# A change to a kernel

A Trainium2 kernel in raw Bass. Each change is traced through the code before it is run; then its result is given, and at the end why.

## The inputs

The reference program's inputs, by name, type and shape:

~~~text
x: float32 [6250, 256]
src: int32 [206250]
dst: int32 [206250]
L0_gnn_W: float32 [256, 256]
L0_gnn_att_src: float32 [4, 64]
L0_gnn_att_dst: float32 [4, 64]
L0_gnn_bias: float32 [256]
L0_ffn_ln_w: float32 [256]
L0_ffn_ln_b: float32 [256]
L0_ffn_W: float32 [256, 256]
L0_ffn_b: float32 [256]
~~~

## The kernel

This version passes the check below. Parts that the changes do not touch are left out, as marked.

~~~python
import itertools
import concourse.bass as bass
from concourse import mybir
from contextlib import ExitStack
F32 = mybir.dt.float32
I32 = mybir.dt.int32
I16 = mybir.dt.int16
U32 = mybir.dt.uint32
U16 = mybir.dt.uint16
BF16 = mybir.dt.bfloat16
ALU = mybir.AluOpType
ACT = mybir.ActivationFunctionType
AX = mybir.AxisListType
N, C, H, HID = 6250, 256, 4, 64
E_IN = 206250
P = 128
NT = -(-N // P)
# ... lines 18 to 20 left out
assert FULL == P - 1
HR = HID + 1
SUMS = H * HR
ROW = SUMS + H
T = 13
# ... lines 26 to 29 left out
assert 0 < E_LAST <= CW
R = 4
TURNS = STEPS // R
assert TURNS * R == STEPS
L = T + 1
# ... lines 35 to 38 left out
assert NSB * SB == EPAD and NSB == 4 * P and CW == 4 * SB
NS = NT + 1
BATCH = [0, 2, 5, *range(10, NS + 1, 5)]
assert BATCH[-1] == NS
RL = 14
QT = 7
NQ = NT // QT
assert NQ * QT == NT
NEG = -1.0e30
SLOPE = 0.2
EPS = 1e-5
PAD_DST = 8191
ITERS = 30
# ... lines 52 to 73 stand in the diff
    seen, of = [0] * ring, []
    for q, m in enumerate(marks):
# ... lines 76 to 151 stand in the diff
    def add(self, ins):
        self.n += 1
        return ins.then_inc(self.sem, 1)
    def mark(self):
        return self.base + self.n
    def wait(self, mark=None):
        self.eng.wait_ge(self.sem, self.reg + (self.mark() if mark is None else mark))
def turns(eng, count, body, chain=None, written=1):
    for i in range(written):
        start = chain.n if chain else 0
        body(i)
    if written == count:
# ... lines 164 to 167 left out
    with eng.Fori(written, count) as i:
# ... lines 169 to 171 left out
    if chain:
        assert chain.n == per
        chain.base, chain.n, chain.reg = chain.base + per * (count - written), 0, 0
# ... lines 175 to 179 left out
def schedule(stages, ring):
    def body(i):
        for u in range(ring):
            for stage, lag in stages:
                at = back(i, u, lag, ring)
                if at:
                    stage(*at)
    return body
def drain(stages, ring, steps):
    for extra in range(max(lag for _, lag in stages)):
        for stage, lag in stages:
            if lag > extra:
                k = steps + extra - lag
                stage(k // ring, k % ring)
def part_tiles(b):
    return b * QT, (b + 1) * QT
def wait_count(eng, sem, count):
    if isinstance(count, int) and count <= 0:
        return
    eng.wait_ge(sem, count)
def node_rows(ap, t0, t1):
    pieces = []
    for p0, p1 in ((0, FULL // 16 * 16), (FULL // 16 * 16, FULL)):
        pieces.append((p0, p1, t0, t1, ap[p0 * NT:p1 * NT, :].rearrange("(p i) c -> p i c", i=NT)[:, t0:t1, :]))
    n = min(max(REST - t0, 0), t1 - t0)
    if n:
        pieces.append((FULL, P, t0, t0 + n, ap[FULL * NT + t0:FULL * NT + t0 + n, :].rearrange("(a i) c -> a i c", a=1)))
    return pieces
def build(nc, x, src, dst, gW, att_src, att_dst, gbias, ln_w, ln_b, fW, fb, out):
    dram = dict(
# ... lines 210 to 216 left out
    with ExitStack() as ctx:
        sb = lambda name, shape, dt=F32: ctx.enter_context(nc.sbuf_tensor(name, shape, dt))
        sem = lambda name: ctx.enter_context(nc.semaphore(name))
        res = dict(
            ident=sb("ident", [P, P]),
            ones=sb("ones", [P, P]),
            X=sb("X", [P, NT, C]),
# ... lines 224 to 235 left out
            WT=sb("WT", [P, 2, C]),
            b100=sb("b100", [P, C]),
        )
        *attend, s_merged = attention(nc, sem, res, dram, x, src, dst, gW, att_src, att_dst, gbias, ln_w, ln_b, fW, fb)
        iterate = scan_ffn(nc, sem, res, dram, out, s_merged)
        with nc.Block() as block:
            @block.sync
            def _(sp):
                attend[0](sp)
                iterate[0](sp)
            @block.gpsimd
            def _(pool):
                attend[1](pool)
                iterate[1](pool)
            @block.scalar
            def _(act):
                attend[2](act)
                iterate[2](act)
            @block.vector
            def _(dve):
                attend[3](dve)
                iterate[3](dve)
            @block.tensor
            def _(pe):
                attend[4](pe)
                iterate[4](pe)
def attention(nc, sem, res, dram, x, src, dst, gW, att_src, att_dst, gbias, ln_w, ln_b, fW, fb):
    ident, ones, X, mv, rstd, ve = (res[n] for n in ("ident", "ones", "X", "mv", "rstd", "ve"))
# ... lines 264 to 269 left out
    assert ZR * P == EPAD + NODES
    with ExitStack() as ctx:
# ... lines 272 to 277 left out
        assert R == 4
        early = G[:, 0:2, :, :].rearrange("p r t f -> p (r t f)")
        HROW = 2 * QT * ROW
        assert HROW + RL * SB // 2 <= 2 * T * ROW
        hrow = early[:, 0:HROW].rearrange("p (a t f) -> p a t f", a=2, t=QT)
        LR = early[:, HROW:HROW + RL * SB // 2].bitcast(I16).rearrange("p (a c) -> p a c", a=RL)
        assert CW * H <= 2 * T * ROW
# ... lines 285 to 291 left out
        part = sb("part", [P, 1])
# ... lines 293 to 297 left out
        first = sb("first", [P, 1])
# ... lines 299 to 312 left out
        RS = sb("RS", [P, 2, H, HR, T])
        flat, flat1 = (RS[:, n, :, :, :].rearrange("p h f t -> p (h f t)") for n in range(2))
        assert CW + JB * 512 // 2 + 4 * P + C <= SUMS * T
# ... lines 316 to 318 left out
        gbb = flat1[:, SUMS * T - C:SUMS * T]
        ends = [0, *itertools.accumulate((2 * C, 2 * WID, 2 * WID, 2 * C, 4 * C))]
# ... lines 321 to 336 left out
        last_row, fixed, earlier = (spare[:, 4 * H * P + n * ROW:4 * H * P + (n + 1) * ROW] for n in range(3))
# ... lines 338 to 349 left out
        psum = ctx.enter_context(nc.psum_tensor("psum", [P, 8 * 512], F32))
        bank = [psum[:, i * 512:(i + 1) * 512] for i in range(8)]
# ... lines 352 to 356 left out
        ps_m, ps_w = psum[:, 0:SUMS * T].rearrange("p (h f t) -> p h f t", h=H, t=T), bank[7][:, 0:H * L]
# ... lines 358 to 426 left out
        def gathered(eng, k):
            for q in range(FLY):
                eng.wait_ge(s_g[q], 16 * (((k + 1) * T - q + FLY - 1) // FLY))
        def sync_prepare(sp):
# ... lines 431 to 451 left out
            for b in range(NQ):
                sp.wait_ge(s_hrow, (b + 1) * QT)
# ... lines 454 to 470 left out
        def scalar_prepare(act):
# ... lines 472 to 485 left out
            def copy_x(t):
# ... lines 487 to 489 left out
                nc.scalar.activation(xT[:, t % 2, :, :], ps_xt[t % 2][:, 0:C].rearrange("p (k n) -> p k n", k=2),
                                     ACT.Copy).then_inc(s_xtc, 1)
            def logits(t):
                act.wait_ge(s_h, t + 1)
                act.wait_ge(s_rstd, t + 1)
                nc.scalar.activation(adsum[:, t, :], ps_h[t % HB][:, ROW:WID], ACT.Copy, scale=rstd[:, t:t + 1]).then_inc(s_adsum, 1)
# ... lines 496 to 499 left out
            for i0, i1 in zip(BATCH, BATCH[1:]):
                for i in range(i0, i1):
                    count_blocks(i)
                act.wait_ge(s_sign, i1)
                nc.scalar.activation(cidx[:, i0:i1], sign1[:, i0:i1], ACT.Copy, scale=0.5, bias=NSB / 2).then_inc(s_cidx, 1)
# ... lines 505 to 509 left out
        def scalar_attend(act):
# ... lines 511 to 536 left out
            for h in range(H):
                wait_count(act, s_fill, h - 1)
                nc.scalar.activation(ps_fill[h % 2], raw[:, :, h], ACT.Copy).then_inc(s_head, 1)
# ... lines 540 to 550 left out
            nc.scalar.activation(tail[:, :], G[:, R - 1, T - 1, :], ACT.Copy).then_inc(s_tail, 1)
        def gpsimd_prepare(pool):
# ... lines 553 to 566 left out
            g.memset(nullrow[:, SUMS:ROW], NEG).then_inc(s_pads, 1)
            ch.add(g.memset(half_neg[:, :], -0.5))
            def find_row(i):
                if i in BATCH:
                    pool.wait_ge(s_cidx, BATCH.index(i) + 1)
# ... lines 572 to 578 left out
            def root(b):
# ... lines 580 to 582 left out
                g.tensor_tensor(rstd[:, t0:t1], ve[:, t0:t1], half_neg[:, t0:t1], ALU.pow).then_inc(s_rstd, QT)
# ... lines 584 to 615 left out
        def vector_prepare(dve):
# ... lines 617 to 668 left out
            def stats(t):
# ... lines 670 to 672 left out
                ins = v.bn_stats(bst[:, t, :], X[:, t, :])
# ... lines 674 to 682 left out
            def rows(t):
# ... lines 684 to 687 left out
                v.scalar_tensor_tensor(out=hrow[:, b % 2, t % QT, :], in0=ps_h[t % HB][:, 0:ROW], scalar=rstd[:, t:t + 1],
                                       in1=brow[:, :], op0=ALU.mult, op1=ALU.add).then_inc(s_hrow, 1)
# ... lines 690 to 696 left out
            LAG = 40
# ... lines 698 to 727 left out
            v.tensor_scalar(ZC[:, :], KEEP[:, :], -1.0, -NEG, ALU.add, ALU.mult).then_inc(s_init, 1)
# ... lines 729 to 762 left out
            for h in range(H):
                dve.wait_ge(s_head, h + 1)
                v.tensor_tensor_scan(AD[:, h, :], KEEP[:, :], ps_fill[h % 2], 0.0, ALU.mult, ALU.add).then_inc(s_fill, 1)
        def vector_attend(dve):
# ... lines 767 to 802 left out
            def messages(k):
# ... lines 804 to 810 left out
                done["msg"] = ch.mark()
            def carry_in(k):
                ch.wait(done["msg"])
                dve.wait_ge(s_sums, H * k)
                for h in range(H):
                    first = ps_m[:, h, :, 0:1]
                    last = v.scalar_tensor_tensor(out=first, in0=RS[:, (k - 1) % 2, h, :, T - 1:T], scalar=decay[:, k % R, h:h + 1],
                                                  in1=first, op0=ALU.mult, op1=ALU.add)
                ch.add(last)
                done["msg"] = ch.mark()
            def sums_of(k, h):
# ... lines 822 to 824 left out
                v.tensor_tensor_scan(RS[:, k % 2, h, :, :].rearrange("p f t -> p (f t)"), keep[:, k % 2, :, :].rearrange("p f t -> p (f t)"),
                                     ps_m[:, h, :, :].rearrange("p f t -> p (f t)"), 0.0, ALU.mult, ALU.add).then_inc(s_sums, 1)
            for k in range(STEPS):
# ... lines 828 to 831 left out
                for h, stage in enumerate((logit_leaky, max_forward, max_backward, below_max)):
                    stage(k)
# ... lines 834 to 840 left out
        def tensor_prepare(pe):
# ... lines 842 to 849 left out
            def transposes(t):
                if t % QT == 0:
                    pe.wait_ge(s_x[t // QT], 48 if t < REST else 32)
                if t >= 2:
                    pe.wait_ge(s_xtc, t - 1)
                for k in range(2):
                    last = nc.tensor.transpose(ps_xt[t % 2][:, k * P:(k + 1) * P], X[:, t, k * P:(k + 1) * P], ident[:, :])
# ... lines 857 to 873 left out
            for a in range(2):
                for k in range(2):
                    nc.tensor.transpose(ps_xt[a][:, k * P:(k + 1) * P], fWr[:, k, a * P:(a + 1) * P], ident[:, :])
# ... lines 877 to 888 left out
        def scalar_fix(act):
# ... lines 890 to 892 left out
            nc.scalar.activation(twT.rearrange("p h q -> p (h q)"), ps_twT, ACT.Copy).then_inc(s_twc, 1)
            act.wait_ge(s_ediff, 1)
            nc.scalar.activation(escale, ediff, ACT.Exp).then_inc(s_escale, 1)
        def tensor_fix(pe):
# ... lines 897 to 899 left out
            for h in range(H):
                last = nc.tensor.transpose(ps_twT[:, h * P:(h + 1) * P], tw[:, h, :], ident[:, :])
            last.then_inc(s_twT, 1)
            pe.wait_ge(s_twc, 1)
            for h in range(H):
                last = nc.tensor.matmul(ps_tsum[:, h * HR:(h + 1) * HR], twT[:, h, :], tail[:, h * HR:(h + 1) * HR],
                                        start=True, stop=True)
            last.then_inc(s_tsum, 1)
        def vector_fix(dve):
            ch = Chain(dve, s_dfix)
            v = nc.vector
            heads = lambda ap: ap[:, 0:SUMS].rearrange("p (h f) -> p h f", h=H)
            dve.wait_ge(s_tail, 1)
            for h in range(H):
                last = v.tensor_scalar(tdiag[:, h, :], ident[:, :], tail[:, SUMS + h:SUMS + h + 1], None, ALU.mult)
            last.then_inc(s_tdiag, 1)
            dve.wait_ge(s_trow, 1)
            ch.add(v.tensor_tensor(tm, ps_trow.rearrange("p (h q) -> p h q", h=H),
                                   maskneg[:, :].unsqueeze(1).to_broadcast([P, H, P]), ALU.add))
# ... lines 919 to 921 left out
            v.tensor_tensor(tm, tm, tmax.unsqueeze(2).to_broadcast([P, H, P]), ALU.subtract).then_inc(s_tlog, 1)
            dve.wait_ge(s_e1, 16)
            ch.add(v.tensor_tensor(emax, tmax, last_row[:, SUMS:ROW], ALU.max))
            ch.wait()
            v.tensor_tensor(ediff[:, 0, :], last_row[:, SUMS:ROW], emax, ALU.subtract)
            v.tensor_tensor(ediff[:, 1, :], tmax, emax, ALU.subtract).then_inc(s_ediff, 1)
            v.tensor_copy(fixed[:, SUMS:ROW], emax)
            dve.wait_ge(s_escale, 1)
            v.tensor_tensor(heads(fixed), heads(last_row), escale[:, 0, :].unsqueeze(2).to_broadcast([P, H, HR]), ALU.mult)
            dve.wait_ge(s_tsum, 1)
            ch.add(v.tensor_tensor(heads(earlier), heads(ps_tsum), escale[:, 1, :].unsqueeze(2).to_broadcast([P, H, HR]), ALU.mult))
            ch.wait()
            v.tensor_tensor(fixed[:, 0:SUMS], fixed[:, 0:SUMS], earlier[:, 0:SUMS], ALU.add).then_inc(s_fixed, 1)
        def sync(sp):
            sync_prepare(sp)
            with nc.allow_non_contiguous_dma(reason="a step's indices of each partition"):
# ... lines 938 to 960 left out
def scan_ffn(nc, sem, res, dram, out, s_merged):
    ident, mv, rstd, nmr, ve, bst, half_neg = (res[n] for n in ("ident", "mv", "rstd", "nmr", "ve", "bst", "half_neg"))
    X, WT, b100, eself, end_idx = (res[n] for n in ("X", "WT", "b100", "eself", "end_idx"))
    haug, sums = dram["haug"], dram["sums"]
    with ExitStack() as ctx:
        sb = lambda name, shape, dt=F32: ctx.enter_context(nc.sbuf_tensor(name, shape, dt))
        Hs = sb("Hs", [P, NT, C])
        own = sb("own", [P, 2, QT, ROW])
        S = sb("S", [P, 2, QT, ROW])
        th, h1, hs = (sb(n, [P, RT, CH * C]) for n in ("th", "h1", "hs"))
        h2, h2T = (sb(n, [P, RX, CH * C]) for n in ("h2", "h2T"))
        turned = nc.dram_tensor("turned", (RX, P, 2 * CH * C), U16).ap()
        nmax = sb("nmax", [P, 2, QT, H])
        below = sb("below", [P, 2, 2, QT, H])
        share = sb("share", [P, 2, 2, QT, H])
        den = sb("den", [P, 2, QT, H])
        part = sb("partw", [P, 2, 2, QT, H])
        cst = sb("cst", [P, RV, CH, 9])
        cmv = sb("cmv", [P, RV, CH, 2])
# ... lines 980 to 989 stand in the diff
        s_share = sem("s_share")
# ... lines 991 to 996 stand in the diff
        s_added = sem("s_added")
        s_x1var = sem("s_x1var")
        s_x1root = sem("s_x1root")
        s_norm = sem("s_norm")
        s_aff = sem("s_aff")
        s_tanh = sem("s_tanh")
        s_add = sem("s_add")
        s_silu = sem("s_silu")
        s_ve = sem("s_ve")
        s_r = sem("s_r")
        s_xp = sem("s_xp")
        s_h2T = sem("s_h2T")
        s_prod = sem("s_prod")
        s_dffn = sem("s_dffn")
        s_bn = sem("s_bn")
        s_pffn = sem("s_pffn")
        s_split = sem("s_split")
        s_sent = [sem(f"s_sent{n}") for n in range(RT)]
        s_turned = [sem(f"s_turned{n}") for n in range(RX)]
        s_fin = sem("s_fin")
        s_out = sem("s_out")
# ... lines 1018 to 1051 stand in the diff
            sp.wait_ge(s_merged, 16)
            for b in range(FRONT + 2):
# ... lines 1054 to 1075 stand in the diff
            ch = Chain(pool, s_pffn)
            g = nc.gpsimd
# ... lines 1078 to 1085 stand in the diff
            def roots(b):
                t0, t1 = FT[b:b + 2]
                pool.wait_ge(s_x1var, b + 1)
# ... lines 1089 to 1104 stand in the diff
            for b in range(FRONT):
                for i in range(FT[b + 1] - FT[b]):
                    end_row(b, i)
            for b in range(2):
                roots(b)
                for q in (2 * b, 2 * b + 1):
                    add(At(q))
            for q in range(4):
                root(At(q), 1)
# ... lines 1114 to 1133 stand in the diff
                n = FT[b + 1] - FT[b]
                nc.scalar.activation(share[:, b % 2, :, 0:n, :], below[:, b % 2, :, 0:n, :], ACT.Exp).then_inc(s_share, 1)
            def own_tile(b, i):
                if i == 0:
                    act.wait_ge(s_own[b], 16)
                    act.wait_ge(s_part, b + 1)
                for h in range(H):
                    o = own[:, b % 2, i, h * HR:h * HR + HID]
                    last = nc.scalar.activation(o, o, ACT.Copy, scale=part[:, b % 2, 1, i, h:h + 1])
                return last
            def normalise(b, i):
                t = FT[b] + i
                if i == 0:
                    act.wait_ge(s_x1root, b + 1)
                last = nc.scalar.activation(Hs[:, t, :], X[:, t, :], ACT.Identity,
                                            scale=rstd[:, t:t + 1], bias=nmr[:, t:t + 1])
                if t % CH or t == NT - 1:
                    last.then_inc(s_norm, 1)
            def front_own(b):
                for i in range(OWN_ACT[b]):
                    last = own_tile(b, i)
                last.then_inc(s_ownw, 1)
            def front_rows(b):
                for i in range(FT[b + 1] - FT[b]):
# ... lines 1158 to 1180 stand in the diff
                n = q.w * C
# ... lines 1182 to 1189 stand in the diff
                shares(b)
                front_own(b)
            front_rows(0)
            tanh(At(0))
            tanh(At(1))
            shares(2)
            silu(At(0))
            silu(At(1))
            front_own(2)
            front_rows(1)
            tanh(At(2))
            tanh(At(3))
            copy_t(At(0))
            copy_t(At(1))
            silu(At(2))
            silu(At(3))
            copy_t(At(2))
            copy_t(At(3))
# ... lines 1208 to 1233 stand in the diff
            v = nc.vector
            ch.add(v.memset(cst[:, :, :, 6:8], 0.0))
            ch.add(v.memset(cst[:, :, :, 8:9], C * EPS))
            ch.wait()
            def shares(b):
                t0, t1 = FT[b:b + 2]
                i, n = b % 2, t1 - t0
                for q in range(FLY):
                    dve.wait_ge(s_S[q], 16 * ((t1 - q + FLY - 1) // FLY))
                ch.add(v.tensor_tensor(nmax[:, i, 0:n, :], S[:, i, 0:n, SUMS:ROW], eself[:, t0:t1, :], ALU.max))
                ch.wait()
                v.tensor_tensor(below[:, i, 0, 0:n, :], S[:, i, 0:n, SUMS:ROW], nmax[:, i, 0:n, :], ALU.subtract)
                v.tensor_tensor(below[:, i, 1, 0:n, :], eself[:, t0:t1, :], nmax[:, i, 0:n, :], ALU.subtract).then_inc(s_below, 1)
            def norms(b):
                i, n = b % 2, FT[b + 1] - FT[b]
                d = den[:, i, 0:n, :]
                dve.wait_ge(s_share, b + 1)
                ch.add(v.tensor_tensor(d, S[:, i, 0:n, HID:SUMS:HR], share[:, i, 0, 0:n, :], ALU.mult))
                ch.wait()
                ch.add(v.tensor_tensor(d, d, share[:, i, 1, 0:n, :], ALU.add))
# ... lines 1254 to 1256 left out
                v.tensor_tensor(part[:, i, :, 0:n, :], share[:, i, :, 0:n, :], d.unsqueeze(1).to_broadcast([P, 2, n, H]),
                                ALU.mult).then_inc(s_part, 1)
            def tile_heads(ap, width):
                return ap[:, :, 0:H * width].rearrange("p t (h f) -> p t h f", h=H)[:, :, :, 0:HID]
            def weighted(to, rows, b, a, i0, i1):
                return v.tensor_tensor(tile_heads(to, HID if a == 0 else HR), tile_heads(rows, HR),
                                       part[:, b % 2, a, i0:i1, :].unsqueeze(3).to_broadcast([P, i1 - i0, H, HID]), ALU.mult)
            def gathered(b, i0, i1):
                return weighted(Hs[:, FT[b] + i0:FT[b] + i1, :], S[:, b % 2, i0:i1, :], b, 0, i0, i1)
# ... lines 1266 to 1274 stand in the diff
            def spread(b, i):
                return v.bn_stats(bst[:, FT[b] + i, :], X[:, FT[b] + i, :])
            def means(b):
                t0, t1 = FT[b:b + 2]
                for t in range(t0, t1):
                    last = v.bn_aggr(mv[:, t, :], bst[:, t, :])
                ch.add(last)
                ch.wait()
                v.tensor_scalar(nmean[:, t0:t1], mv[:, t0:t1, 0], -1.0, None, ALU.mult)
                v.tensor_scalar(ve[:, t0:t1], mv[:, t0:t1, 1], EPS, 1.0 / (HS * HS), ALU.add, ALU.mult).then_inc(s_x1var, 1)
            def all_added(b):
                n = FT[b + 1] - FT[b]
                dve.wait_ge(s_agg, b + 1)
                added(b, 0, n, ps_sum[b]).then_inc(s_added, 1)
                dve.wait_ge(s_added, b + 1)
                for i in range(n):
                    last = spread(b, i)
                ch.add(last)
                ch.wait()
                means(b)
            def all_weighted(b):
                n = FT[b + 1] - FT[b]
                dve.wait_ge(s_part, b + 1)
# ... lines 1298 to 1305 stand in the diff
                    shares(due(q, "below")[0])
                if due(q, "norm"):
                    norms(due(q, "norm")[0])
                if due(q, "scale"):
# ... lines 1310 to 1345 stand in the diff
                    b = due(q, "mean")[0]
# ... lines 1347 to 1369 stand in the diff
                                             scalar=rs[:, q.v, a:a + 1], in1=b100[:, :], op0=ALU.mult, op1=ALU.add)
                if a == q.w - 1:
                    ins.then_inc(s_aff, 1)
            def final(j):
                w = SHORT if j == NC - 1 else CH
                dve.wait_ge(s_aff, SEEN[j] + 1)
                v.scalar_tensor_tensor(out=chunk_rows(X, j, w), in0=chunk_rows(Hs, j, w), scalar=1.0 / HS,
                                       in1=chunk_rows(X, j, w), op0=ALU.mult, op1=ALU.add).then_inc(s_fin, 1)
# ... lines 1378 to 1383 left out
                all_weighted(b)
            all_added(0)
            all_added(1)
            shares(2)
            norms(2)
            all_weighted(2)
            for q in range(4):
                spread_of(At(q))
# ... lines 1392 to 1399 stand in the diff
                if leads:
                    stats(lead)
                if lags:
                    affine(lag, 0)
                if leads:
# ... lines 1405 to 1413 stand in the diff
            def add_own(b):
                pe.wait_ge(s_scaled, b + 1)
                pe.wait_ge(s_ownw, b + 1)
                for j in range(FT[b + 1] - FT[b]):
                    to = heads(ps_sum[b][:, j * C:(j + 1) * C], HID)
# ... lines 1419 to 1440 stand in the diff
                                                WT[:, k, :], start=(k == 0), stop=(k == 1))
                last.then_inc(s_prod, 1)
            add_own(0)
            add_own(1)
            transposes(At(0))
            transposes(At(1))
            add_own(2)
            product(At(0))
            product(At(1))
            transposes(At(2))
            transposes(At(3))
# ... lines 1452 to 1464 stand in the diff
    import numpy as np
    import concourse.bacc as bacc
    from concourse.bass_utils import run_bass_kernel_spmd
    arrays = {
        "x": x, "src": src, "dst": dst, "gnn_W": L0_gnn_W, "att_src": L0_gnn_att_src,
        "att_dst": L0_gnn_att_dst, "gnn_bias": L0_gnn_bias, "ln_w": L0_ffn_ln_w, "ln_b": L0_ffn_ln_b,
        "ffn_W": L0_ffn_W, "ffn_b": L0_ffn_b,
    }
    arrays = {n: np.ascontiguousarray(a) for n, a in arrays.items()}
    arrays["src"] = arrays["src"].view(np.uint32)
    nc = bacc.Bacc("TRN2", target_bir_lowering=False, num_devices=1)
    args = [nc.dram_tensor(n, a.shape, mybir.dt.from_np(a.dtype), kind="ExternalInput").ap() for n, a in arrays.items()]
    out = nc.dram_tensor("out", (N, C), F32, kind="ExternalOutput").ap()
    build(nc, *args, out)
    return run_bass_kernel_spmd(nc, [arrays], core_ids=[0]).results[0]["out"]
~~~

## The check

Each version is built for the chip and then run in the instruction-level simulator with its race detector on. The run must end, and the outputs must be finite and agree with the reference within bounds. A version can fail by a data race, a semaphore race, a deadlock, NaN or inf, wrong values, a read of memory that it has not written, or a refusal by the build. The simulator fills memory that was never written with NaN and refuses most reads of bytes that still belong to an earlier tile. The race detector takes semaphore waits and drains, with what follows from them, as order. Queue order serves between TensorE's matmuls and transposes, except in the row-tile case below; on another engine it does not order a compute instruction's write after an earlier compute instruction's read, whatever the distance. It also counts as data races, when nothing orders them, two engines on one PSUM bank and 32-partition quadrant, reads included; two matmuls from different row tiles of one tiling mode into one bank and quadrant; and two Pool instructions in which different Q7 cores both read or both write the same 16 partitions, the cores being counted from each operand's start partition. A wait on an engine's compute instruction covers its earlier compute instructions. Most reads of SBUF or PSUM bytes last written under another tensor's name are refused, padding included.

## Change 1, to the kernel above

~~~diff
--- before.py
+++ after.py
@@ -52,22 +52,65 @@
 CH = 2
 NC = -(-NT // CH)
 SHORT = NT - (NC - 1) * CH
-U = 5
-assert NC % U == 0 and CH == 2 and SHORT == 1
-LAG = 12
-JOIN, NA, NB = 7, 10, 17
-LATER = list(range(NA, NC))
-ORDER = (list(range(JOIN)) * LAG + list(range(NA)) * (ITERS - LAG) + (list(range(NA, NB)) + list(range(JOIN, NA))) * LAG
-         + LATER * (ITERS - LAG) + list(range(NB, NC)) * LAG)
+assert CH == 2 and SHORT == 1
+FT = [0, 4, 8, 14, 21, 28, 35, 42, NT]
+NF = len(FT) - 1
+FRONT = 3
+JOIN = FT[FRONT] // CH
+assert FT[FRONT] == CH * JOIN
+OWN_ACT = [2, 2, 3]
+assert all(b - a == QT for a, b in zip(FT[FRONT:], FT[FRONT + 1:]))
+HS = 100.0
+class Plan:
+    def __init__(self, fetch, pace, below, share, norm, scale, own, add, both, step, mean, root, ready, every):
+        n = QT
+        self.at = dict(fetch=(fetch, pace, n), below=(below, 1, 1), share=(share, 1, 1), norm=(norm, 1, 1),
+                       scale=(scale, step, n), own=(own, step, n), add=(add, step, n), both=(both, step, n),
+                       spread=(both + 1, step, n), mean=(mean, 1, 1), root=(root, 1, 1), ready=(ready, every, n))
+    def last(self, stage):
+        first, every, count = self.at[stage]
+        return first + every * (count - 1)
+PLANS = {FRONT: Plan(5, 3, 25, 33, 34, 35, 41, 43, 43, 4, 70, 77, 80, 2)}
+for b in range(FRONT + 1, NF):
+    q = 24 + 80 * (b - FRONT - 1)
+    PLANS[b] = Plan(q, 8, q + 54, q + 62, q + 63, q + 64, q + 70, q + 72, q + 72, 11, q + 141, q + 148, q + 151, 3)
+def due(q, stage):
+    for b, plan in PLANS.items():
+        first, every, count = plan.at[stage]
+        i = q.n - first
+        if 0 <= i < every * count and i % every == 0:
+            return b, i // every
+    return None
+def ready_at(j):
+    t = min(CH * j + CH, NT) - 1
+    if t < FT[FRONT]:
+        return 0
+    b = (t - FT[FRONT]) // QT + FRONT
+    first, every, _ = PLANS[b].at["ready"]
+    return first + every * (t - FT[b]) + 1
 ALL = ITERS * NC
-assert len(ORDER) == ALL and len(LATER) % U == 0
-FAR0 = JOIN * LAG
-TURN = len(LATER)
-RT, RX, RV, G3 = 3, 5, TURN, 3
-assert TURN % RT == 0 and TURN % RX == 0 and TURN % G3 == 0 and FAR0 % G3 == 0 and ALL % G3 == 0
-NEAR_J = list(range(NC))
-assert NC - 1 in NEAR_J
-FAR = [q >= FAR0 and j not in NEAR_J for q, j in enumerate(ORDER)]
+FAR0 = 84
+APART, WIDE = JOIN, 10
+FAVOUR = 8
+def passes():
+    left, last, made = [ITERS] * NC, [-ALL] * NC, []
+    for q in range(ALL):
+        apart = APART if q < FAR0 + WIDE else WIDE
+        free = [j for j in range(NC) if left[j] and ready_at(j) <= q and q - last[j] >= apart]
+        j = max(free, key=lambda j: (left[j] - FAVOUR * (j < WIDE), -last[j], -j))
+        made.append(j)
+        left[j] -= 1
+        last[j] = q
+    return made
+ORDER = passes()
+SEEN = {}
+FORMER = []
+for q, j in enumerate(ORDER):
+    FORMER.append(SEEN.get(j))
+    SEEN[j] = q
+RT, RX, RV, G3 = 3, 5, 15, 3
+assert RV % G3 == 0 and FAR0 % G3 == 0 and ALL % G3 == 0
+FAR = [q >= FAR0 and q % 3 != 2 and j != NC - 1 for q, j in enumerate(ORDER)]
 def tally(marks):
     return list(itertools.accumulate(int(m) for m in marks))
 def ring_tally(marks, ring):
@@ -76,76 +119,26 @@
         seen[q % ring] += int(m)
         of.append(seen[q % ring])
     return of
-PASS = [q + 1 for q in range(ALL)]
 NEARS = tally(not f for f in FAR)
 FARS = tally(FAR)
 SENT = ring_tally(FAR, RT)
 TURNED = ring_tally(FAR, RX)
 ROOTS = [q + 1 if q < FAR0 else FAR0 + (q - FAR0) // G3 + 1 for q in range(ALL)]
-XB = [0, 1, 2, 0, 1]
-BANKED = []
-for q in range(ALL):
-    same = [p for p in range(max(q - 2 * TURN, 0), q) if not FAR[p] and XB[p % RX] == XB[q % RX]]
-    BANKED.append(NEARS[same[-1]] if same else 0)
-TOGETHER = ORDER.index(NC - 1) + 1
-LOOPS = ITERS - LAG - 1
-OUT = [0, JOIN, NA, NB, 20, 23, NC]
-APART = TOGETHER + LOOPS * len(LATER)
-assert all(ORDER[q] == LATER[(q - TOGETHER) % len(LATER)] for q in range(TOGETHER - len(LATER), APART))
-SEEN = {}
-FORMER = []
-for q, j in enumerate(ORDER):
-    FORMER.append(SEEN.get(j))
-    SEEN[j] = q
-FT = [0, 4, 8, 14, 21, 28, 35, 42, NT]
-NF = len(FT) - 1
-FRONT = 3
-assert FT[FRONT] == CH * JOIN
-OWN_ACT = [2, 2, 3]
-assert all(b - a == QT for a, b in zip(FT[FRONT:], FT[FRONT + 1:]))
-class Plan:
-    def __init__(self, fetch, pace, below, share, norm, scale, own, add, step, mean, root, ready, every):
-        n = QT
-        self.at = dict(fetch=(fetch, pace, n), below=(below, 1, 1), share=(share, 1, 1), norm=(norm, 1, 1),
-                       scale=(scale, step, n), own=(own, step, n), add=(add, step, n), both=(add + 1, step, n),
-                       spread=(add + 2, step, n), mean=(mean, 1, 1), root=(root, 1, 1), ready=(ready, every, n))
 AHEAD, BEHIND = 3, 2
-DONE = {q0 + 3 * (j - j0) + BEHIND: j for j0, j1, q0 in ((0, JOIN, SEEN[0] + 5), (JOIN, NA, SEEN[JOIN] + 5), (NA, NB, APART + 2))
-        for j in range(j0, j1)}
-DONE.update({SEEN[j] + 2 + BEHIND: j for j in range(NB, NC)})
-PLANS = {FRONT: Plan(5, 3, 25, 33, 34, 35, 42, 43, 4, 70, 77, 80, 2)}
-for b in range(FRONT + 1, NF):
-    q = 24 + 67 * (b - FRONT - 1)
-    PLANS[b] = Plan(q, 8, q + 54, q + 62, q + 63, q + 64, q + 71, q + 72, 9, q + 130, q + 138, q + 141, 3)
-def due(q, stage):
-    if q.r is not None:
-        return None
-    for b, plan in PLANS.items():
-        first, every, count = plan.at[stage]
-        i = q.n - first
-        if 0 <= i < every * count and i % every == 0:
-            return b, i // every
-    return None
-HS = 100.0
+DONE = {q + BEHIND + 2: j for j, q in SEEN.items()}
+FINISHED = {DONE[d]: n + 1 for n, d in enumerate(sorted(DONE))}
+OUT = [(10, 14), (14, 17), (17, 21), (21, NC), (0, 4), (4, 7), (7, 9), (9, 10)]
+assert sorted(j for a, b in OUT for j in range(a, b)) == list(range(NC))
 class At:
-    def __init__(self, n, r=None):
-        self.n, self.r, self.j, self.w = n, r, None, 0
-        if 0 <= n < ALL:
-            self.j = ORDER[n]
+    def __init__(self, n):
+        self.n = n
+        self.runs = 0 <= n < ALL
+        if self.runs:
+            self.j, self.far = ORDER[n], FAR[n]
             self.w = SHORT if self.j == NC - 1 else CH
-            self.u, self.v, self.t = n % RX, n % RV, n % RT
-            self.far = FAR[n]
+            self.u, self.v, self.t, self.x = n % RX, n % RV, n % RT, NEARS[n] % 2
     def on(self, d):
-        return At(self.n + d, self.r)
-    def runs(self):
-        return 0 <= self.n < ALL
-    def of(self, table, less=0, times=1):
-        n, rise = self.n, 0
-        if self.r is not None:
-            rise = table[n + TURN] - table[n]
-            assert all(table[n + k * TURN] == table[n] + k * rise for k in range(LOOPS))
-        first = times * (table[n] - less)
-        return first if self.r is None or not rise else self.r * (times * rise) + first
+        return At(self.n + d)
 class Chain:
     def __init__(self, eng, sem):
         self.eng, self.sem, self.base, self.n, self.reg = eng, sem, 0, 0, 0
@@ -980,10 +973,11 @@
         rs = sb("rs", [P, RV, CH])
         nmean = sb("nmean", [P, NT])
         psum = ctx.enter_context(nc.psum_tensor("ps", [P, 8 * 512], F32))
-        assert U == 5 and FT[1] * C == 2 * 512 == (FT[2] - FT[1]) * C and (FT[3] - FT[2]) * C == 3 * 512
+        assert FT[1] * C == 2 * 512 == (FT[2] - FT[1]) * C and (FT[3] - FT[2]) * C == 3 * 512
         ps_sum = [psum[:, n * 512:m * 512] for n, m in ((4, 6), (6, 8), (0, 3))]
         ps_g = [psum[:, n * 512:(n + 1) * 512] for n in (3, 7, 0, 1, 2)]
-        ps_x = [psum[:, n * 512:(n + 1) * 512] for n in (4, 5, 6)]
+        ps_x = [psum[:, n * 512:(n + 1) * 512] for n in (4, 5)]
+        ps_m = [psum[:, 6 * 512 + n * C:6 * 512 + (n + 1) * C] for n in range(2)]
         s_own = [sem(f"s_own{b}") for b in range(NF)]
         s_S = [sem(f"s_S{q}") for q in range(FLY)]
         s_below = sem("s_below")
@@ -991,6 +985,8 @@
         s_part = sem("s_part")
         s_ownw = sem("s_ownw")
         s_ownt = sem("s_ownt")
+        s_weighted = sem("s_weighted")
+        s_joined = sem("s_joined")
         s_taken = sem("s_taken")
         s_scaled = sem("s_scaled")
         s_agg = sem("s_agg")
@@ -1018,34 +1014,27 @@
         FIRST, MID, LAST = 0, 1, 2
         def chunk_rows(ap, j, w):
             return ap[:, j * CH:j * CH + w, :].rearrange("p a c -> p (a c)")
-        def iterate(eng, step, after):
-            for q in range(TOGETHER):
+        def iterate(step, after):
+            for q in range(ALL + after):
                 step(At(q))
-            with eng.Fori(0, LOOPS) as r:
-                for n in range(TOGETHER, TOGETHER + TURN):
-                    step(At(n, r))
-            for q in range(APART, ALL + after):
-                step(At(q))
+        def tiles_before(b):
+            return QT * (b - FRONT)
         def sync(sp):
             def own_rows(b):
                 t0, t1 = FT[b:b + 2]
                 sp.dma_start(own[:, b % 2, 0:t1 - t0, :], haug.rearrange("(p i) c -> p i c", i=NT)[:, t0:t1, :]).then_inc(s_own[b], 16)
             def send(q):
-                sp.wait_ge(s_split, q.of(FARS))
-                sp.nop(nofuse=True)
-                wait_count(sp, s_turned[q.u], q.of(TURNED, 1, 16))
-                sp.nop(nofuse=True)
+                sp.wait_ge(s_split, FARS[q.n])
+                wait_count(sp, s_turned[q.u], 16 * (TURNED[q.n] - 1))
                 sp.dma_start(turned[q.u, :, :], hs[:, q.t, :].bitcast(U16)).then_inc(s_sent[q.t], 16)
             def turn(q):
-                sp.wait_ge(s_sent[q.t], q.of(SENT, 0, 16))
-                sp.nop(nofuse=True)
-                wait_count(sp, s_prod, q.of(PASS, RX))
-                sp.nop(nofuse=True)
+                sp.wait_ge(s_sent[q.t], 16 * SENT[q.n])
+                wait_count(sp, s_prod, q.n + 1 - RX)
                 sp.dma_start_transpose(h2T[:, q.u, :].bitcast(U16).rearrange("p (b n) -> p b n", n=2 * P),
                                        turned[q.u, :, :].rearrange("p (l c) -> (p l) c", l=2)).then_inc(s_turned[q.u], 16)
             parts = [0]
             def store(j0, j1):
-                sp.wait_ge(s_fin, j1)
+                sp.wait_ge(s_fin, max(FINISHED[j] for j in range(j0, j1)))
                 for p0, p1, t0, t1, rows in node_rows(out, j0 * CH, min(j1 * CH, NT)):
                     sp.dma_start(rows, X[p0:p1, t0:t1, :]).then_inc(s_out, 16)
                     parts[0] += 1
@@ -1054,22 +1043,22 @@
                 if b >= 2:
                     sp.wait_ge(s_agg, b - 1)
                 own_rows(b)
-            loads = {PLANS[b - 2].at["add"][0] + PLANS[b - 2].at["add"][1] * (QT - 1) + 4: b for b in range(FRONT + 2, NF)}
-            stores = {max(d for d, j in DONE.items() if j0 <= j < j1) + 4: (j0, j1) for j0, j1 in zip(OUT, OUT[1:])}
+            loads = {PLANS[b - 2].last("add") + 2: b for b in range(FRONT + 2, NF)}
+            stores = {max(SEEN[j] for j in range(j0, j1)) + BEHIND + 6: (j0, j1) for j0, j1 in OUT}
+            assert len(stores) == len(OUT)
             def step(p):
-                if p.r is None and p.n in loads:
+                if p.n in loads:
                     b = loads[p.n]
-                    sp.wait_ge(s_taken, b - FRONT - 1)
+                    sp.wait_ge(s_joined, tiles_before(b - 1))
                     own_rows(b)
-                if p.r is None and p.n in stores:
+                if p.n in stores:
                     store(*stores[p.n])
-                if p.runs() and p.far:
+                if p.runs and p.far:
                     send(p)
-                q = p.on(-2)
-                if q.runs() and q.far:
+                q = p.on(-1)
+                if q.runs and q.far:
                     turn(q)
-            iterate(sp, step, 2 + 10)
-            assert max(stores) < ALL + 12
+            iterate(step, BEHIND + 7)
             sp.wait_ge(s_out, 16 * parts[0])
         def gpsimd(pool):
             pool.wait_ge(s_merged, 16)
@@ -1078,8 +1067,10 @@
             def end_row(b, i):
                 t = FT[b] + i
                 wait_count(pool, s_S[t % FLY], 16 * (t // FLY))
-                if i == 0 and b >= 2:
+                if i == 0 and 2 <= b < FRONT + 2:
                     pool.wait_ge(s_scaled, b - 1)
+                if i == 0 and b >= FRONT + 2:
+                    pool.wait_ge(s_weighted, tiles_before(b - 1))
                 pool.indirect_dma_start(out=S[:, b % 2, i, :], out_offset=None, in_=sums[:, :],
                                         in_offset=bass.IndirectOffsetOnAxis(ap=end_idx[:, t:t + 1], axis=0),
                                         ).then_inc(s_S[t % FLY], 16)
@@ -1089,16 +1080,22 @@
                 ch.add(g.tensor_tensor(rstd[:, t0:t1], ve[:, t0:t1], half_neg[:, t0:t1], ALU.pow))
                 ch.wait()
                 g.tensor_tensor(nmr[:, t0:t1], rstd[:, t0:t1], nmean[:, t0:t1], ALU.mult).then_inc(s_x1root, 1)
+            def own_tile(b, i):
+                if i == 0:
+                    pool.wait_ge(s_own[b], 16)
+                    pool.wait_ge(s_part, b + 1)
+                o = own[:, b % 2, i, 0:SUMS].rearrange("p (h f) -> p h f", h=H)[:, :, 0:HID]
+                g.tensor_tensor(o, o, part[:, b % 2, 1, i, :].unsqueeze(2).to_broadcast([P, H, HID]), ALU.mult).then_inc(s_ownt, 1)
             def add(q):
-                pool.wait_ge(s_tanh, q.of(PASS))
-                wait_count(pool, s_silu, q.of(PASS, RT))
+                pool.wait_ge(s_tanh, q.n + 1)
+                wait_count(pool, s_silu, q.n + 1 - RT)
                 pool.nop(nofuse=True)
                 n = q.w * C
                 g.tensor_tensor(h1[:, q.t, 0:n], chunk_rows(Hs, q.j, q.w), th[:, q.t, 0:n], ALU.add).then_inc(s_add, 1)
             def root(q, count):
-                last = q.on(count - 1)
-                pool.wait_ge(s_ve, last.of(PASS))
-                wait_count(pool, s_aff, last.of(PASS, RV))
+                last = q.n + count - 1
+                pool.wait_ge(s_ve, last + 1)
+                wait_count(pool, s_aff, last + 1 - RV)
                 of = slice(q.v, q.v + count)
                 g.tensor_tensor(rs[:, of, :], cmv[:, of, :, 1], half_neg[:, 0:count * CH].rearrange("p (a c) -> p a c", c=CH),
                                 ALU.pow).then_inc(s_r, 1)
@@ -1114,20 +1111,22 @@
             roots(2)
             add(At(4))
             def step(p):
-                if p.r is None and p.n < 5:
+                if p.n < 5:
                     return
                 if due(p, "fetch"):
                     end_row(*due(p, "fetch"))
                 if due(p, "root"):
                     roots(due(p, "root")[0])
-                if p.runs():
+                if p.runs:
                     add(p)
+                if due(p, "own"):
+                    own_tile(*due(p, "own"))
                 q = p.on(-3)
                 if 4 <= q.n < FAR0:
                     root(q, 1)
                 if q.n >= FAR0 and q.n % G3 == G3 - 1:
                     root(q.on(1 - G3), G3)
-            iterate(pool, step, 3)
+            iterate(step, 3)
         def scalar(act):
             def shares(b):
                 act.wait_ge(s_below, b + 1)
@@ -1158,23 +1157,23 @@
                     normalise(b, i)
             def silu(q):
                 n = q.w * C
-                act.wait_ge(s_add, q.of(PASS))
-                wait_count(act, s_ve, q.of(PASS, RX))
+                act.wait_ge(s_add, q.n + 1)
+                wait_count(act, s_ve, q.n + 1 - RX)
                 if q.n >= RX:
-                    before = q.on(-RX)
-                    if before.far:
-                        act.wait_ge(s_split, before.of(FARS))
+                    before = q.n - RX
+                    if FAR[before]:
+                        act.wait_ge(s_split, FARS[before])
                     else:
-                        act.wait_ge(s_xp, before.of(NEARS))
+                        act.wait_ge(s_xp, NEARS[before])
                 nc.scalar.activation(h2[:, q.u, 0:n], h1[:, q.t, 0:n], ACT.Silu, scale=1.0 / HS).then_inc(s_silu, 1)
             def copy_t(q):
                 n = q.w * C
-                act.wait_ge(s_xp, q.of(NEARS))
-                wait_count(act, s_prod, q.of(PASS, RX))
-                nc.scalar.activation(h2T[:, q.u, 0:n], ps_x[XB[q.u]][:, 0:n], ACT.Copy).then_inc(s_h2T, 1)
+                act.wait_ge(s_xp, NEARS[q.n])
+                wait_count(act, s_prod, q.n + 1 - RX)
+                nc.scalar.activation(h2T[:, q.u, 0:n], ps_x[q.x][:, 0:n], ACT.Copy).then_inc(s_h2T, 1)
             def split(q):
-                act.wait_ge(s_silu, q.of(PASS))
-                wait_count(act, s_sent[q.t], q.of(SENT, 1, 16))
+                act.wait_ge(s_silu, q.n + 1)
+                wait_count(act, s_sent[q.t], 16 * (SENT[q.n] - 1))
                 nc.scalar.activation(hs[:, q.t, :].bitcast(U16).rearrange("p (l c) -> p l c", l=2),
                                      h2[:, q.u, :].bitcast(U16).rearrange("p (c l) -> p l c", l=2), ACT.Copy).then_inc(s_split, 1)
             def tanh(q):
@@ -1182,8 +1181,8 @@
                 if FORMER[q.n] is None:
                     act.wait_ge(s_norm, q.j + 1)
                 else:
-                    act.wait_ge(s_aff, q.of(PASS, q.n - FORMER[q.n]))
-                wait_count(act, s_add, q.of(PASS, RT))
+                    act.wait_ge(s_aff, FORMER[q.n] + 1)
+                wait_count(act, s_add, q.n + 1 - RT)
                 act.nop(nofuse=True)
                 nc.scalar.activation(th[:, q.t, 0:n], chunk_rows(Hs, q.j, q.w), ACT.Tanh, scale=1.0 / HS).then_inc(s_tanh, 1)
             for b in range(2):
@@ -1208,26 +1207,24 @@
             front_rows(2)
             tanh(At(4))
             def step(p):
-                if p.r is None and p.n < 5:
+                if p.n < 5:
                     return
                 if due(p, "share"):
                     shares(due(p, "share")[0])
-                if due(p, "own"):
-                    own_tile(*due(p, "own")).then_inc(s_ownt, 1)
                 if due(p, "ready"):
                     normalise(*due(p, "ready"))
-                if p.runs():
+                if p.runs:
                     tanh(p)
                 q = p.on(-2)
-                if q.runs() and q.far:
+                if q.runs and q.far:
                     split(q)
                 q = p.on(-1)
-                if q.runs():
+                if q.runs:
                     silu(q)
                 q = p.on(-3)
                 if 4 <= q.n < ALL and not q.far:
                     copy_t(q)
-            iterate(act, step, 3)
+            iterate(step, 3)
         def vector(dve):
             dve.wait_ge(s_merged, 16)
             ch = Chain(dve, s_dffn)
@@ -1266,9 +1263,6 @@
             def own_rows(b, i0, i1):
                 o = own[:, b % 2, i0:i1, :]
                 return weighted(o, o, b, 1, i0, i1)
-            def own_added(b, i0, i1):
-                hs = tile_heads(Hs[:, FT[b] + i0:FT[b] + i1, :], HID)
-                return v.tensor_tensor(hs, hs, tile_heads(own[:, b % 2, i0:i1, :], HR), ALU.add)
             def added(b, i0, i1, agg):
                 xs = X[:, FT[b] + i0:FT[b] + i1, :].rearrange("p t c -> p (t c)")
                 return v.scalar_tensor_tensor(out=xs, in0=agg, scalar=0.0, in1=xs, op0=ALU.max, op1=ALU.add)
@@ -1298,8 +1292,6 @@
                 ch.add(gathered(b, 0, n))
                 dve.wait_ge(s_own[b], 16)
                 own_rows(b, OWN_ACT[b], n).then_inc(s_scaled, 1)
-            def hs_rows(b, i0, i1):
-                return Hs[:, FT[b] + i0:FT[b] + i1, :].rearrange("p t c -> p (t c)")
             at = {}
             def later_part(q):
                 if due(q, "below"):
@@ -1310,36 +1302,15 @@
                     b, i = due(q, "scale")
                     if i == 0:
                         dve.wait_ge(s_part, b + 1)
-                    ins = gathered(b, i, i + 1)
-                    if i == QT - 1:
-                        ins.then_inc(s_scaled, 1)
-                    else:
-                        ch.add(ins)
-                        at[b, "scaled"] = ch.mark()
-                if due(q, "add"):
-                    b, i = due(q, "add")
-                    if i < QT - 1:
-                        ch.wait(at[b, "scaled"])
-                    else:
-                        dve.wait_ge(s_scaled, b + 1)
-                    dve.wait_ge(s_ownt, (b - FRONT) * QT + i + 1)
-                    ins = own_added(b, i, i + 1)
-                    if i == QT - 1:
-                        ins.then_inc(s_taken, 1)
-                    else:
-                        ch.add(ins)
-                        at[b, "own"] = ch.mark()
+                    gathered(b, i, i + 1).then_inc(s_weighted, 1)
                 if due(q, "both"):
                     b, i = due(q, "both")
-                    if i < QT - 1:
-                        ch.wait(at[b, "own"])
-                    else:
-                        dve.wait_ge(s_taken, b - FRONT + 1)
-                    ch.add(added(b, i, i + 1, hs_rows(b, i, i + 1)))
-                    at[b, "added"] = ch.mark()
+                    n = tiles_before(b) + i
+                    dve.wait_ge(s_joined, n + 1)
+                    added(b, i, i + 1, ps_m[n % 2]).then_inc(s_taken, 1)
                 if due(q, "spread"):
                     b, i = due(q, "spread")
-                    ch.wait(at[b, "added"])
+                    dve.wait_ge(s_taken, tiles_before(b) + i + 1)
                     ch.add(spread(b, i))
                     at[b, "spread"] = ch.mark()
                 if due(q, "mean"):
@@ -1347,23 +1318,23 @@
                     ch.wait(at[b, "spread"])
                     means(b)
             def stats(q):
-                dve.wait_ge(s_silu, q.of(PASS))
-                wait_count(dve, s_ve, q.of(PASS, RV))
+                dve.wait_ge(s_silu, q.n + 1)
+                wait_count(dve, s_ve, q.n + 1 - RV)
                 for a in range(q.w):
                     last = v.bn_stats(cst[:, q.v, a, 0:6], h2[:, q.u, a * C:(a + 1) * C])
                 last.then_inc(s_bn, 1)
             def moments(q):
-                dve.wait_ge(s_bn, q.of(PASS))
+                dve.wait_ge(s_bn, q.n + 1)
                 if q.n >= RV:
-                    dve.wait_ge(s_r, q.on(-RV).of(ROOTS))
+                    dve.wait_ge(s_r, ROOTS[q.n - RV])
                 dve.nop(nofuse=True)
                 for a in range(q.w):
                     last = v.bn_aggr(cmv[:, q.v, a, :], cst[:, q.v, a, :])
                 last.then_inc(s_ve, 1)
             def affine(q, a):
                 if a == 0:
-                    dve.wait_ge(s_prod, q.of(PASS))
-                    dve.wait_ge(s_r, q.of(ROOTS))
+                    dve.wait_ge(s_prod, q.n + 1)
+                    dve.wait_ge(s_r, ROOTS[q.n])
                 if a >= q.w:
                     return
                 ins = v.scalar_tensor_tensor(out=Hs[:, q.j * CH + a, :], in0=ps_g[q.u][:, a * C:(a + 1) * C],
@@ -1392,8 +1363,7 @@
             all_added(2)
             def step(p):
                 lead = p.on(AHEAD)
-                if p.r is None:
-                    later_part(p)
+                later_part(p)
                 leads = 4 <= lead.n < ALL
                 lag = p if p.n < FAR0 else p.on(-BEHIND)
                 lags = p.n < FAR0 or FAR0 <= lag.n < ALL
@@ -1405,9 +1375,9 @@
                     moments(lead)
                 if lags:
                     affine(lag, 1)
-                if p.r is None and p.n in DONE:
+                if p.n in DONE:
                     final(DONE[p.n])
-            iterate(dve, step, BEHIND + 2)
+            iterate(step, BEHIND + 2)
         def tensor(pe):
             def heads(ap, width):
                 return ap[:, 0:H * width].rearrange("p (h f) -> p h f", h=H)[:, :, 0:HID]
@@ -1419,22 +1389,30 @@
                     nc.tensor.matmul(to, ident[:, :], heads(Hs[:, FT[b] + j, :], HID), start=True, stop=False)
                     last = nc.tensor.matmul(to, ident[:, :], heads(own[:, b % 2, j, :], HR), start=False, stop=True)
                 last.then_inc(s_agg, 1)
+            def add_tile(b, i):
+                n = tiles_before(b) + i
+                pe.wait_ge(s_weighted, n + 1)
+                pe.wait_ge(s_ownt, n + 1)
+                wait_count(pe, s_taken, n - 1)
+                to = heads(ps_m[n % 2], HID)
+                nc.tensor.matmul(to, ident[:, :], heads(Hs[:, FT[b] + i, :], HID), start=True, stop=False)
+                nc.tensor.matmul(to, ident[:, :], heads(own[:, b % 2, i, :], HR), start=False, stop=True).then_inc(s_joined, 1)
             def transposes(q):
-                if q.r is None and q.n in (0, 2):
-                    pe.wait_ge(s_added, q.n // 2 + 1)
-                pe.wait_ge(s_silu, q.of(PASS))
-                wait_count(pe, s_h2T, q.of(BANKED))
+                if q.n == 0:
+                    pe.wait_ge(s_added, 1)
+                pe.wait_ge(s_silu, q.n + 1)
+                wait_count(pe, s_h2T, NEARS[q.n] - 2)
                 for n in range(q.w * 2):
-                    last = nc.tensor.transpose(ps_x[XB[q.u]][:, n * P:(n + 1) * P], h2[:, q.u, n * P:(n + 1) * P], ident[:, :])
+                    last = nc.tensor.transpose(ps_x[q.x][:, n * P:(n + 1) * P], h2[:, q.u, n * P:(n + 1) * P], ident[:, :])
                 last.then_inc(s_xp, 1)
             def product(q):
-                if q.r is None and q.n in (1, 2):
+                if q.n in (1, 2):
                     pe.wait_ge(s_added, q.n + 1)
                 if q.far:
-                    pe.wait_ge(s_turned[q.u], q.of(TURNED, 0, 16))
+                    pe.wait_ge(s_turned[q.u], 16 * TURNED[q.n])
                 else:
-                    pe.wait_ge(s_h2T, q.of(NEARS))
-                wait_count(pe, s_aff, q.of(PASS, RX))
+                    pe.wait_ge(s_h2T, NEARS[q.n])
+                wait_count(pe, s_aff, q.n + 1 - RX)
                 for a in range(q.w):
                     for k in range(2):
                         last = nc.tensor.matmul(ps_g[q.u][:, a * C:(a + 1) * C], h2T[:, q.u, (a * 2 + k) * P:(a * 2 + k + 1) * P],
@@ -1452,13 +1430,15 @@
             product(At(2))
             product(At(3))
             def step(p):
+                if due(p, "add"):
+                    add_tile(*due(p, "add"))
                 if 4 <= p.n < ALL and not p.far:
                     transposes(p)
                 if 4 + 2 <= p.n < FAR0 + 2:
                     product(p.on(-2))
                 if p.n >= FAR0 + 4:
                     product(p.on(-4))
-            iterate(pe, step, 4)
+            iterate(step, 4)
         return sync, gpsimd, scalar, vector, tensor
 def kernel(x, src, dst, L0_gnn_W, L0_gnn_att_src, L0_gnn_att_dst, L0_gnn_bias,
            L0_ffn_ln_w, L0_ffn_ln_b, L0_ffn_W, L0_ffn_b):
~~~

### Trace

1. Hunks in order.
 - Constants: `passes()` computes ORDER; FT and Plan move up; `step` becomes 4 for block 3 and 11 for later blocks; FAR marks two passes in three from 84 on.
 - Tables: PASS, XB, BANKED and TOGETHER go; FINISHED is new; `At` loses `r`, `of` and the loop.
 - PSUM: `ps_x` shrinks to banks 4 and 5; `ps_m` is two 256-column halves of bank 6.
 - Semaphores: `s_weighted` and `s_joined` are new; `s_taken` now counts tiles.
 - Sync: waits become integers, nops go, loads wait on `s_joined`, and stores follow FINISHED.
 - Pool: `own_tile` is new, and fetches wait on `s_weighted`.
 - Scalar: own tiles leave the steps; the silu, copy and split waits are rewritten.
 - Vector: `own_added` goes; `added` reads `ps_m`.
 - Tensor: `add_tile` is new, the transposes use two banks, and full unrolling replaces Fori.

2. Does `passes()` ever meet an empty `free`? NC = 25 and JOIN = 7. Chunks 0 to 6 are ready at 0, so the order is cyclic with gap 7 up to 82. `ready_at(7)` = 80+2*1+1 = 83, `ready_at(8)` = 87 and `ready_at(9)` = 91. From 83 the picks are 7, 6, 0, 1, 8, 2, 3, 7, 9, 4, 5 (83 to 93). At 94 the gap must be 10, and chunk 6, last at 84, qualifies; at 95 chunk 0, last at 85. The cycle then has ten chunks until 176, each with passes left. No empty set arises in that range.

3. Does the `ps_x` ring of two hold? `q.x = NEARS[n] % 2`, and near pass number m waits `s_h2T >= m-2`, so the previous user of that bank has been copied out. Banks 4 and 5 were `ps_sum[0]`. `transposes(At(0))` waits `s_added >= 1`, which follows the vector read of that region. Closed.

4. `h2` slot reuse: silu(q) waits `s_ve` at q-4 (pass q-5), and either `s_split` or `s_xp` for that pass. Both readers are covered. `h2T` reuse waits `s_prod >= q.n+1-RX`. `th` reuse waits `s_add`, and `h1` reuse waits `s_silu` at a lag of 3. These close.

5. Transposing DMAs are all issued on sync, one stream. `s_turned[u]` reaches 16*(TURNED-1) before `send` rewrites `turned[u]`, and `s_sent` reaches 16*SENT before the transpose reads it. With three `s_sent` semaphores, a further increment on slot t comes from a send whose split waited for the previous one at `s_sent[q.t]`. No mixed increments.

6. Pool `own_tile`: the output and first input are the same access pattern in `own`, and `part` is a `[P, H]` broadcast, all in SBUF, so no PSUM operand reaches Pool. It waits `s_own[b]` and `s_part >= b+1`. Its readers are the identity matmuls, which wait `s_ownt >= n+1`. The reload of `own` waits `s_joined >= tiles_before(b-1)`, which is all tiles of block b-2. Closed.

7. S slot reuse: `end_row(b, 0)` for b >= 5 waits `s_weighted >= tiles_before(b-1)`, which is every `gathered` of block b-2, and later than its `norms` on the chained vector queue. For b = 4 it waits `s_scaled >= 3`, which block 2 supplies. Closed.

8. Is bank 6 free when first used by `ps_m`? It belonged to `ps_sum[1]`. `product(At(1))` waits `s_added >= 2` on the tensor queue long before step 43. Closed.

9. Do `ps_m[0]` and `ps_m[1]` stay apart? Their columns are disjoint, 0 to 255 and 256 to 511 of bank 6, but it is one bank over all four quadrants. The Trainium skill's PSUM page says that two engines on one bank and quadrant collide even at disjoint columns, and asks for guarding by bank and quadrant. TensorE's writes are guarded by `wait_count(pe, s_taken, n - 1)`. For n = 1 that is 0, no wait. For n = 2 it is 1, tile 0 only. So tile n-1 may still be being read by `added(b, i, i + 1, ps_m[n % 2])` while tile n is written into the same bank.

10. Does some other wait order these? Block 3: scale i is at 35+4i, own at 41+4i, add at 43+4i and both at 43+4i. The read of tile 0 is in vector step 43, after `s_joined >= 1`. The write of tile 1 is in tensor step 47.
 - `s_weighted >= 2` comes from vector step 39, before the read.
 - `s_ownt >= 2` comes from Pool step 45, behind root(41) of Pool step 44, which waits `s_ve >= 42`: moments(41), vector step 38.
 - Tensor step 46, `transposes(46)`, waits `s_silu >= 47`. silu(46) waits `s_ve >= 42`; tanh(46) waits `s_aff >= FORMER[46]+1 = 40`.
 - `product(44)` waits `s_aff >= 40`, the affine of pass 39 in vector step 39.
 - `s_h2T` leads to copy_t(44), which waits `s_prod >= 40`; no later vector work.
 The newest vector work known to TensorE is in step 39. The read in step 43 is not covered.

11. The reverse direction: could the read be ordered after the write? It waits `s_joined >= 1` only. Earlier vector work needs product(42), tensor step 44, and silu(45). None depends on tensor step 47. The two accesses are unordered.

12. Middle and last tiles of block 3: n = 3 writes at step 55 and waits `s_taken >= 2`; tile 2 is read in vector step 51, while product(52) waits `s_aff >= 48`, vector step 47. n = 6 writes at step 67 with affine(59) known; the read of tile 5 is in step 63. The gap repeats.

13. Later blocks have step 11 and passes beyond FAR0. With the read at vector step r, the write is at tensor step r+11. product(r+6) at tensor step r+10 waits `s_aff >= r+2`, affine(r+1), issued in vector step r+3, after the read. A wait on a later compute instruction covers the engine's earlier compute instruction, so those blocks are ordered. The fault lies in block 3, whose stride is 4.

14. Deadlock: at step 43 the vector wait for `s_joined` needs tensor step 43, whose inputs are Pool step 41 and vector step 35. No cycle appears. Stores wait on FINISHED counts that follow `final` order. The lines left out do not bear on the `add_tile` and `added` accesses to bank 6.

15. Forecast: the build and the schedule should hold, and the race detector should report a PSUM bank conflict on bank 6, TensorE's `add_tile` of tile n against the vector `added` of tile n-1, first for tiles 1 and 0 of block 3. The missing order holds on every schedule, since no chain of waits joins the two.

Verdict before the run: it fails with a data race (chance of passing: 9 in 100).

### Result

The version failed with a data race.

~~~text
PsumBankConflict: PSUM bank conflict (core 0): PE WRITE(ps) and the earlier DVE READ(ps) both use PSUM bank 6, partitions 0-31, and nothing orders them: the earlier instruction is DVE instruction #2867 and engine PE is only synchronized with DVE instructions through #2853.
Prior Instruction I-30945 : DVE TensorScalarPtr wait:S[s_joined]>=1 out=[dt.float32@X_set+3584:[[12544, 128], [1, 256]]] in=[dt.float32@ps_set+3072:[[4096, 128], [1, 256]], 0, dt.float32@X_set+3584:[[12544, 128], [1, 256]]] op0=AluOpType.max reverse0=False op1=AluOpType.add reverse1=False apply_transpose=False is_tensor_scalar_addr=False is_scalar_tensor_tensor=True is_tensor_tensor_scan=False negate_second_output=False  update:S[s_taken]++1
Current Instruction I-41332 :  PE Matmult wait:S[s_ownt]>=2 out=[dt.float32@ps_set+3328:[[4096, 128], [1, 256]]] in=[dt.float32@Hs_set+3840:[[12544, 128], [1, 256]], dt.float32@ident_set:[[128, 128], [1, 128]]] start_tensor_calc=True stop_tensor_calc=False tile_size=(128, 128) tile_position=(0, 0) 
~~~

## Trying a fix

Steps 9 and 10 found this fault: I-41332 is tile 1's first matmul into `ps_m[1]` in bank 6, and DVE #2867 is `added` reading tile 0 from `ps_m[0]`. PE knows DVE only through #2853. The slip is `n - 1`; tile n needs n takes.

~~~diff
--- before.py
+++ after.py
@@ -1394,5 +1394,5 @@
                 pe.wait_ge(s_weighted, n + 1)
                 pe.wait_ge(s_ownt, n + 1)
-                wait_count(pe, s_taken, n - 1)
+                wait_count(pe, s_taken, n)
                 to = heads(ps_m[n % 2], HID)
                 nc.tensor.matmul(to, ident[:, :], heads(Hs[:, FT[b] + i, :], HID), start=True, stop=False)
~~~

With a count of n, every read of tiles 0 to n-1 completes before TensorE writes tile n, so bank 6 has one user at a time. For tile 1, tensor step 47 waits on vector step 43, which needs tile 0's join from tensor step 43, so no cycle appears; later strides are 11. The sum is unchanged. The remaining risk is a second fault in the large rewrite that this early stop hid, perhaps in later blocks or stores. Chance of passing: 84 in 100.

The patched version passed the check.

The run confirms that `wait_count(pe, s_taken, n)` cures the bank 6 race and that no deadlock or second fault follows in the simulator; the patched version was not run on a chip. It gives up the overlap of one tile's write with the previous tile's read, so the second half of `ps_m` no longer buys anything. Spacing block 3's tiles wider in `PLANS` would be another place; no run tried it.

## Why change 1 failed

The rule is the PSUM page's in the Trainium skill: two engines on one bank and quadrant collide even at disjoint columns. Before the change, `own_added` summed later tiles in SBUF, and bank 6 held a transpose buffer guarded through `BANKED`. A chip would be exposed too: if the accesses overlap, the page gives `PSUM_COLLISION` and wrong read data. Whether they would overlap in time is not run.

The trace in hindsight. Steps 9 and 10 decided it, and the patched version bears their finding out.

Step 1 says that `step` "becomes 4 for block 3"; it was 4 before the change too, and the later blocks' value moves from 9 to 11. Step 10 says: "The newest vector work known to TensorE is in step 39". silu(46) sits in scalar step 47 behind tanh(47), which waits `s_aff >= 41`, the affine of pass 40 in vector step 40. `copy_t(44)` follows both in that scalar step, so "no later vector work" is false of it in the same way. The read in step 43 stays uncovered, so the finding stands.

Step 13's claim that the later blocks were already ordered is not tested: the first run stopped in block 3, and the patch puts the wait on every block.

To carry over. When a change double-buffers PSUM between two engines with both halves in one bank and in the same 32-partition quadrants, check that the write of one half is ordered, directly or through other waits, against the other engine's read of the other half, and include waits carried by earlier instructions on each queue when tracing indirect order.
